# A change to a kernel

A Trainium2 kernel in raw Bass. Each change is traced through the code before it is run; then its result is given, and at the end why.

## The inputs

From the reference program:

~~~python
kernel_name = 'mk_conv_preact_d4_conv_nchw8_8ea6ff'
~~~

The reference program's inputs, by name, type and shape:

~~~text
x: float32 [8192, 8, 16, 16]
L0_conv_core0: float32 [1, 8, 8, 8]
L0_conv_core1: float32 [8, 16, 16, 8]
L0_conv_core2: float32 [8, 16, 16, 1]
L0_conv_bias: float32 [8, 16, 16]
L1_conv_lin_w: float32 [8, 8, 9]
L1_conv_lin_b: float32 [8, 8]
L1_conv_gamma: float32 [8]
L1_conv_beta: float32 [8]
L3_conv_lin_w: float32 [8, 8, 9]
L3_conv_lin_b: float32 [8, 8]
L3_conv_gamma: float32 [8]
L3_conv_beta: float32 [8]
~~~

## The kernel

This version passes the check below. Parts that the changes do not touch are left out, as marked.

~~~python
import concourse.bass as bass
from concourse import mybir
from contextlib import ExitStack
F32 = mybir.dt.float32
F16 = mybir.dt.float16
ALU = mybir.AluOpType
ACT = mybir.ActivationFunctionType
P = 128
C, H, W = 8, 16, 16
HW = H * W
FEAT = C * HW
CH = C * H
# ... lines 13 to 15 left out
BANK = 512
# ... lines 17 to 20 left out
CONV_SCALE = 64.0
BLUR_SCALE = 256.0
STAT = 6
TAPS = 9
class Tile:
# ... lines 26 to 31 left out
    def times(self, k, c=0):
        return k * self.base + c if self.loop is None else self.loop * (4 * k) + (k * self.base + c)
    def place(self, ring):
        return self.base % ring
def need(engine, semaphore, value):
    if not isinstance(value, int) or value > 0:
        engine.wait_ge(semaphore, value)
# ... lines 39 to 58 left out
def build_tt_matrix(nc, core0, core1, core2, diag8, w_hi, w_lo):
    half = H // 2
    k = RANK * half
    with ExitStack() as ctx:
# ... lines 63 to 68 left out
        ps = [ctx.enter_context(nc.psum_tensor(f"tt_ps{i}", [P, BANK], F32)) for i in range(8)]
# ... lines 70 to 79 left out
        def place(w, n2, mh, q):
            v = w.rearrange("p (m g) (n k) -> p m g n k", g=2, k=W)
            return v[:, 4 * q:4 * q + 4, mh, :, n2]
# ... lines 83 to 90 left out
        def _(pe):
            pe.wait_ge(cores_in, 32)
            for mh in range(2):
                for n1 in range(H):
                    bank = ps[2 * mh + n1 // 8]
# ... lines 96 to 102 left out
            for i, (n2, mh, q) in enumerate(steps):
                if i >= 8:
                    pe.wait_ge(lo_done, i - 7)
                nc.tensor.matmul(ps[i % 8][:], d[:, n2].rearrange("p a b -> p (a b)"),
# ... lines 107 to 109 left out
        def _(act):
            for i, (n2, mh, q) in enumerate(steps):
                act.wait_ge(w_bank, i + 1)
                nc.scalar.activation(place(w_hi, n2, mh, q), ps[i % 8][:].rearrange("p (m n) -> p m n", m=4),
                                     ACT.Copy, scale=TT_SCALE).then_inc(hi_done, 1)
        @block.vector
        def _(dve):
            dve.wait_ge(diag_in, 16 * (half + 1))
            dve.tensor_tensor(d[:], c2[:].unsqueeze(2).broadcast_to([k, W, half, W]),
                              dg[:].unsqueeze(1).unsqueeze(3).broadcast_to([k, W, half, W]), ALU.mult).then_inc(d_done, 1)
            for mh in range(2):
                for g in range(2):
                    dve.wait_ge(a_banks, 2 * mh + g + 1)
                    dve.tensor_copy(a[:, mh, :, :, 8 * g:8 * g + 8],
                                    ps[2 * mh + g][0:k].rearrange("p (a m n) -> p m n a", a=8, m=C)).then_inc(a_done, 1)
            for i, (n2, mh, q) in enumerate(steps):
                dve.wait_ge(hi_done, i + 1)
                dve.scalar_tensor_tensor(place(w_lo, n2, mh, q), ps[i % 8][:].rearrange("p (m n) -> p m n", m=4),
                                         TT_SCALE, place(w_hi, n2, mh, q), ALU.mult, ALU.subtract).then_inc(lo_done, 1)
def build_conv_matrix(nc, layer, lin_w, shift, c_hi, c_lo):
    with (
        nc.sbuf_tensor(f"{layer}_cv_w", [CH, C, 3, 3], F32) as w,
        nc.sbuf_tensor(f"{layer}_cv_shift", [CH, 3, H], F32) as sh,
        nc.sbuf_tensor(f"{layer}_cv_sum", [CH, 3, C, H], F32) as total,
        nc.sbuf_tensor(f"{layer}_cv_part", [CH, 3, C, H], F32) as part,
        nc.semaphore(f"{layer}_cv_in") as cv_in,
        nc.semaphore(f"{layer}_cv_step") as cv_step,
        nc.Block() as block,
    ):
# ... lines 139 to 145 left out
        def _(dve):
            done = 0
            def tap(out, kh, j):
                return dve.tensor_tensor(out[:, j], w[:, :, kh, 2 - j].unsqueeze(2).broadcast_to([CH, C, H]),
                                         sh[:, kh].unsqueeze(1).broadcast_to([CH, C, H]), ALU.mult)
            dve.wait_ge(cv_in, 16 * (C + 1))
            for kh in range(3):
                for j in range(3):
                    tap(part if kh else total, kh, j).then_inc(cv_step, 1)
                    done += 1
                if kh:
                    dve.wait_ge(cv_step, done)
                    dve.tensor_tensor(total[:], total[:], part[:], ALU.add).then_inc(cv_step, 1)
                    done += 1
                    dve.wait_ge(cv_step, done)
            flat = total[:].rearrange("p j c h -> p (j c h)")
            dve.tensor_scalar(c_hi, flat, CONV_SCALE, None, ALU.mult).then_inc(cv_step, 1)
            done += 1
            dve.wait_ge(cv_step, done)
            dve.scalar_tensor_tensor(c_lo, flat, CONV_SCALE, c_hi, ALU.mult, ALU.subtract).then_inc(cv_step, 1)
def build_blur_matrix(nc, blur, b_hi, b_lo, ident, ident16):
    with (
        nc.sbuf_tensor("bl_f", [P, 2 * HW], F32) as f,
        nc.semaphore("bl_in") as bl_in,
        nc.semaphore("bl_hi") as bl_hi,
        nc.semaphore("bl_lo") as bl_lo,
        nc.Block() as block,
    ):
# ... lines 174 to 177 left out
        def _(dve):
            dve.wait_ge(bl_in, 16)
            dve.tensor_scalar(b_hi, f[:], BLUR_SCALE, None, ALU.mult).then_inc(bl_hi, 1)
            dve.wait_ge(bl_hi, 1)
            dve.scalar_tensor_tensor(b_lo, f[:], BLUR_SCALE, b_hi, ALU.mult, ALU.subtract).then_inc(bl_lo, 1)
            dve.tensor_copy(ident16, ident).then_inc(bl_lo, 1)
def batch_norm_factors(nc, layer, tiles, stats, lin_b, gamma, beta, factor, offset):
    with ExitStack() as ctx:
# ... lines 186 to 196 left out
        ps = ctx.enter_context(nc.psum_tensor(f"{layer}_bn_ps", [P, 2, BANK], F32))
# ... lines 198 to 205 left out
        step = ctx.enter_context(nc.semaphore(f"{layer}_bn_step"))
# ... lines 207 to 221 left out
        def _(pe):
            pe.wait_ge(ones_done, 1)
            pe.wait_ge(means, 1)
            nc.tensor.matmul(ps[:, 0, 0:C], ones[:], mean[:], start=True, stop=True).then_inc(mean_sum, 1)
            pe.wait_ge(spread, 1)
            nc.tensor.matmul(ps[:, 1, 0:C], ones[:], dev[:], start=True, stop=True).then_inc(var_sum, 1)
        @block.vector
        def _(dve):
            done = 0
            def then_wait(instruction):
                nonlocal done
                instruction.then_inc(step, 1)
                done += 1
                dve.wait_ge(step, done)
# ... lines 236 to 240 left out
            then_wait(dve.tensor_reduce(bias[:], lb[:].rearrange("p i o -> p o i"), mybir.AxisListType.X, ALU.add))
            dve.wait_ge(mean_sum, 1)
            then_wait(dve.tensor_copy(mean[:], ps[:, 0, 0:C]))
            then_wait(dve.tensor_tensor(dev[:], mv[:, :, 0], mean[:], ALU.subtract))
            then_wait(dve.tensor_tensor(dev[:], dev[:], dev[:], ALU.mult))
            dve.tensor_tensor(dev[:], dev[:], mv[:, :, 1], ALU.add).then_inc(spread, 1)
            dve.wait_ge(var_sum, 1)
            dve.tensor_scalar(dev[:], ps[:, 1, 0:C], BN_EPS, None, ALU.add).then_inc(var_ready, 1)
            dve.wait_ge(root_done, 2)
            then_wait(dve.tensor_tensor(factor, gm[:], root[:], ALU.mult))
            then_wait(dve.tensor_tensor(mean[:], mean[:], bias[:], ALU.add))
            then_wait(dve.tensor_tensor(bias[:], bias[:], mean[:], ALU.subtract))
            then_wait(dve.tensor_tensor(bias[:], bias[:], factor, ALU.mult))
            then_wait(dve.tensor_tensor(offset, bias[:], bt[:], ALU.add))
def pass_1(nc, tiles, x, tt_bias, w_hi, w_lo, c_hi, c_lo, ident, x1_out_d, y1_out_d, stats_d):
    with ExitStack() as ctx:
        def sb(name, shape, dt=F32):
            return ctx.enter_context(nc.sbuf_tensor(name, shape, dt))
        def sem(name):
            return ctx.enter_context(nc.semaphore(name))
        xs = sb("p1_x", [P, 2, FEAT])
        xhat = sb("p1_xhat", [P, FEAT])
# ... lines 263 to 281 left out
        tt_ps = [ctx.enter_context(nc.psum_tensor(f"p1_tt{i}", [P, BANK], F32)) for i in range(2)]
# ... lines 283 to 290 left out
        xhat_done = sem("p1_xhat_done")
# ... lines 292 to 304 left out
        conv_done = sem("p1_conv_done")
# ... lines 306 to 314 left out
        def _(sp):
            sp.dma_start(bias[:], tt_bias.broadcast_to([P, FEAT])).then_inc(bias_in, 16)
            sp.dma_start(xs[:, 0], x[0]).then_inc(x_in[0], 16)
            sp.dma_start(xs[:, 1], x[1]).then_inc(x_in[1], 16)
            def slot(t):
# ... lines 320 to 323 left out
                if exists(t + 2, tiles):
                    sp.dma_start(xs[:, t.place(2)], x[t.times(1, 2)]).then_inc(x_in[t.place(2)], 16)
# ... lines 326 to 334 left out
        def _(pool):
# ... lines 336 to 339 left out
            def root_x(t):
                pool.wait_ge(x_moments, t.times(1, 1))
                pool.tensor_tensor(x_var[:], x_mv[:, :, 1], eps[:], ALU.add).then_inc(x_vared, 1)
                pool.wait_ge(x_vared, t.times(1, 1))
                pool.tensor_tensor(x_rstd[:], x_var[:], power[:], ALU.pow).then_inc(x_rooted, 1)
            def root_x1(t, g):
                pool.wait_ge(x1_moments, t.times(4, g + 1))
                pool.tensor_tensor(x1_var[:, g:g + 1], x1_mv[:, g, 1:2], eps[:, g:g + 1], ALU.add).then_inc(x1_vared, 1)
                pool.wait_ge(x1_vared, t.times(4, g + 1))
                pool.tensor_tensor(x1_rstd[:, g:g + 1], x1_var[:, g:g + 1], power[:, g:g + 1], ALU.pow).then_inc(x1_rooted, 1)
            def slot(t):
                cur, nxt = exists(t, tiles), exists(t + 1, tiles)
                if nxt:
                    root_x(t + 1)
                if cur:
                    root_x1(t, 1)
                    root_x1(t, 2)
                if nxt:
                    pool.wait_ge(xhat_done, t.times(1, 2))
                    pool.tensor_tensor(xs[:, (t + 1).place(2)], xs[:, (t + 1).place(2)], bias[:], ALU.add).then_inc(x_biased, 1)
                if cur:
                    root_x1(t, 3)
                if nxt:
# ... lines 363 to 365 left out
        def _(pe):
            def transposes(out, source, free_sem, free, done):
                for j in range(4):
                    need(pe, free_sem, free(j))
# ... lines 370 to 372 left out
            def tt(t, n):
                need(pe, x1_done, t.times(4, n - 1))
# ... lines 375 to 381 left out
            def slot(t):
                cur, nxt = exists(t, tiles), exists(t + 1, tiles)
                if cur:
                    for n in range(1, 4):
                        tt(t, n)
                if nxt:
                    pe.wait_ge(xhat_done, t.times(1, 2))
                    transposes(tr_ps, lambda k: xhat[:, P * k:P * k + P], tr1_lo, lambda j: t.times(4, j - 3), tr0)
                    tt(t + 1, 0)
                if cur:
                    pe.wait_ge(x1hat_done, t.times(4, 4))
                    transposes(tr_ps, lambda k: blocks_of(x1hat[:])[:, :, k], tr0_lo,
                               lambda j: t.times(4, j + 5 if nxt else j + 1), tr1)
                    for n in range(4):
                        need(pe, y1_done, t.times(4, n - 1))
# ... lines 397 to 405 left out
                        last.then_inc(conv_done, 1)
            slots(pe, slot, -1, 1, tiles - 3, tiles - 1)
        @block.scalar
        def _(act):
            def slot(t):
                cur, nxt = exists(t, tiles), exists(t + 1, tiles)
                if nxt:
                    for j in range(4):
                        act.wait_ge(tr0, t.times(4, 4 + j + 1))
                        act.activation(xT_hi[:, 4 * j:4 * j + 4, :], tr_ps[j][:].rearrange("p (k b) -> p k b", k=4),
                                       ACT.Copy).then_inc(tr0_hi, 1)
                if cur:
                    for j in range(4):
                        act.wait_ge(tr1, t.times(4, j + 1))
                        act.activation(x1T_hi[:, 4 * j:4 * j + 4, :], tr_ps[j][:].rearrange("p (k b) -> p k b", k=4),
                                       ACT.Copy).then_inc(tr1_hi, 1)
                    need(act, y1_stored, t.times(16))
                    need(act, y1_stats, t.times(1))
                    for n in range(4):
                        act.wait_ge(conv_done, t.times(4, n + 1))
                        act.activation(y1[:, 4 * n:4 * n + 4, :], cv_ps[n % 2][:].rearrange("p (k b) -> p k b", k=4),
                                       ACT.Copy, scale=1.0 / CONV_SCALE).then_inc(y1_done, 1)
            slots(act, slot, -1, 1, tiles - 3, tiles - 1)
        @block.vector
        def _(dve):
            def stats_x(t):
                dve.wait_ge(x_in[t.place(2)], loaded(t, 2))
                for g in range(GROUPS):
                    dve.bn_stats(x_st[:, g, :], group(xs[:, t.place(2)], g))
# ... lines 435 to 438 left out
            def norm_x(t):
                dve.wait_ge(x_rooted, t.times(1, 1))
                need(dve, tr0, t.times(4))
                for g in range(GROUPS):
                    last = dve.tensor_scalar(group(xhat[:], g), group(xs[:, t.place(2)], g), x_mv[:, g, 0:1],
                                             x_rstd[:, g:g + 1], ALU.subtract, ALU.mult)
                last.then_inc(xhat_done, 1)
            def residual(t, g):
                if g == 0:
                    dve.wait_ge(x_biased, t.times(1, 1))
                    need(dve, x1_stored, t.times(16))
                dve.wait_ge(tt_done, t.times(4, g + 1))
                dve.scalar_tensor_tensor(group(x1[:], g), tt_ps[g % 2][:], 1.0 / TT_SCALE, group(xs[:, t.place(2)], g),
                                         ALU.mult, ALU.add).then_inc(x1_done, 1)
# ... lines 453 to 456 left out
            def norm_x1(t, g):
                dve.wait_ge(x1_rooted, t.times(4, g + 1))
                if g == 0:
                    need(dve, tr1, t.times(4))
                dve.tensor_scalar(group(x1hat[:], g), group(x1[:], g), x1_mv[:, g, 0:1], x1_rstd[:, g:g + 1],
                                  ALU.subtract, ALU.mult).then_inc(x1hat_done, 1)
            def low(t, j, lo, hi, hi_done, lo_done):
                dve.wait_ge(hi_done, t.times(4, j + 1))
                dve.tensor_tensor(lo[:, 4 * j:4 * j + 4, :], tr_ps[j][:].rearrange("p (k b) -> p k b", k=4),
                                  hi[:, 4 * j:4 * j + 4, :], ALU.subtract).then_inc(lo_done, 1)
            def slot(t):
                cur, nxt = exists(t, tiles), exists(t + 1, tiles)
                if nxt:
                    stats_x(t + 1)
                if cur:
                    residual(t, 1)
                if nxt:
                    norm_x(t + 1)
                if cur:
# ... lines 476 to 479 left out
                if nxt:
                    for j in range(4):
                        low(t + 1, j, xT_lo, xT_hi, tr0_hi, tr0_lo)
                if cur:
                    norm_x1(t, 3)
                if nxt:
                    residual(t + 1, 0)
                if cur:
                    for j in range(4):
                        low(t, j, x1T_lo, x1T_hi, tr1_hi, tr1_lo)
                if nxt:
                    norm_x1(t + 1, 0)
                if cur:
                    dve.wait_ge(y1_done, t.times(4, 4))
                    need(dve, st_stored, t.times(16))
                    for c in range(C):
                        last = dve.bn_stats(y_st[:, c, :], y1[:, :, H * c:H * c + H])
                    last.then_inc(y1_stats, 1)
            slots(dve, slot, -1, 1, tiles - 3, tiles - 1)
def pass_2(nc, tiles, x1_d, y1_d, factor, offset, b_hi, b_lo, c_hi, c_lo, ident, ident16, x3_d, y3_d, stats_d):
    CG = C // 2
    UNIT = CG * P
    with ExitStack() as ctx:
        def sb(name, shape, dt=F32):
            return ctx.enter_context(nc.sbuf_tensor(name, shape, dt))
        def sem(name):
            return ctx.enter_context(nc.semaphore(name))
        def pair(name):
            return [sem(f"{name}0"), sem(f"{name}1")]
        xs = sb("p2_x", [P, 4, FEAT])
        ys = sb("p2_y", [P, 2, W, CH])
        relu = sb("p2_relu", [P, FEAT])
        xhat = sb("p2_xhat", [P, FEAT])
        x3 = sb("p2_x3", [P, FEAT])
        x3hat = sb("p2_x3hat", [P, FEAT])
        mask = sb("p2_mask", [P, 2, 2, C, P])
        m_hi, m_lo = sb("p2_m_hi", [P, 2, 2, C, P], F16), sb("p2_m_lo", [P, 2, 2, C, P], F16)
        q_hi, q_lo = sb("p2_q_hi", [P, 2, 2, C, P], F16), sb("p2_q_lo", [P, 2, 2, C, P], F16)
        sq = sb("p2_sq", [P, 2, C, P])
        fsq = sb("p2_fsq", [P, 4, UNIT])
        var = sb("p2_var", [P, 4, UNIT])
        weight = sb("p2_weight", [P, 4, UNIT])
        step = sb("p2_step", [P, 4, UNIT])
        over = sb("p2_over", [P, 2, C, P], F16)
        x3T_hi, x3T_lo = sb("p2_x3T_hi", [P, W, P], F16), sb("p2_x3T_lo", [P, W, P], F16)
        y3 = sb("p2_y3", [P, W, CH])
        y_st = sb("p2_y_st", [P, C, STAT])
        st = [sb(f"p2_st{i}", [P, GROUPS, STAT]) for i in range(2)]
        mv = [sb(f"p2_mv{i}", [P, GROUPS, 2]) for i in range(2)]
        ve = [sb(f"p2_ve{i}", [P, GROUPS]) for i in range(2)]
        rstd = [sb(f"p2_rstd{i}", [P, GROUPS]) for i in range(2)]
        nmean = [sb(f"p2_nmean{i}", [P, GROUPS]) for i in range(2)]
        shift = [sb(f"p2_shift{i}", [P, GROUPS]) for i in range(2)]
        power = sb("p2_power", [P, GROUPS])
        eps = sb("p2_eps", [P, GROUPS])
        minus = sb("p2_minus", [P, GROUPS])
        def banks(name, dt=F32):
            return [ctx.enter_context(nc.psum_tensor(f"p2_{name}{i}", [P, 2048 // (4 if dt == F32 else 2)], dt)) for i in range(2)]
        f_ps, q_ps = banks("f"), banks("q")
        ps = banks("a") + banks("b")
        ps = ps[2:] + ps[:2]
        rows_ps = [bank[:].bitcast(F16) for bank in ps[2:]]
        x_in = [sem(f"p2_x_in{i}") for i in range(4)]
        y_in = pair("p2_y_in")
        power_set = sem("p2_power_set")
        relu_done = sem("p2_relu_done")
        x2_done = sem("p2_x2_done")
        moments, negated, vared = pair("p2_moments"), pair("p2_negated"), pair("p2_vared")
        powered, rooted = pair("p2_powered"), pair("p2_rooted")
        xhat_done = sem("p2_xhat_done")
        tr_mask = sem("p2_tr_mask")
        mask_in = sem("p2_mask_in")
        m_hi_done, sq_done, q_hi_done = pair("p2_m_hi"), pair("p2_sq"), pair("p2_q_hi")
        m_lo_done, q_lo_done = pair("p2_m_lo"), pair("p2_q_lo")
        f_done, q_done = sem("p2_f"), sem("p2_q")
        fsq_done, var_done, diff_done = sem("p2_fsq"), sem("p2_var"), sem("p2_diff")
        weight_done, step_done, mask_done = sem("p2_weight"), sem("p2_step"), sem("p2_mask")
        over_done = sem("p2_over")
        tr_over = sem("p2_tr_over")
        x3_done = sem("p2_x3_done")
        x3hat_done = sem("p2_x3hat_done")
        tr_x3, x3_hi_done, x3_lo_done = sem("p2_tr_x3"), sem("p2_x3_hi"), sem("p2_x3_lo")
        conv_done, y3_done = sem("p2_conv"), sem("p2_y3_done")
        y3_stats = sem("p2_y3_stats")
        x3_stored, y3_stored, st_stored = sem("p2_x3_stored"), sem("p2_y3_stored"), sem("p2_st_stored")
# ... lines 565 to 567 left out
        def part(buf, i, cg, half=None):
            if half is None:
                return buf[:, i, :, CG * cg:CG * cg + CG, :]
            return buf[:, i, half, CG * cg:CG * cg + CG, :]
        def flat(ap):
            return ap.rearrange("p c b -> p (c b)")
        @block.sync
        def _(sp):
            sp.dma_start(xs[:, 0], x1_d[0]).then_inc(x_in[0], 16)
            sp.dma_start(ys[:, 0].rearrange("p w k -> p (w k)"), y1_d[0]).then_inc(y_in[0], 16)
            def slot(t):
                f = t + 3
                if exists(f, tiles):
                    need(sp, relu_done, t.times(1, 2))
                    sp.dma_start(ys[:, f.place(2)].rearrange("p w k -> p (w k)"), y1_d[f.times(1)]).then_inc(y_in[f.place(2)], 16)
                if exists(t - 1, tiles):
                    sp.wait_ge(x3_done, t.times(2))
                if exists(f, tiles):
                    sp.dma_start(xs[:, f.place(4)], x1_d[f.times(1)]).then_inc(x_in[f.place(4)], 16)
                if exists(t - 1, tiles):
                    sp.dma_start(x3_d[t.times(1, -1)], x3[:]).then_inc(x3_stored, 16)
                if exists(t - 2, tiles):
                    sp.wait_ge(y3_done, t.times(4, -4))
                    sp.dma_start(y3_d[t.times(1, -2)], y3[:].rearrange("p w k -> p (w k)")).then_inc(y3_stored, 16)
                    sp.wait_ge(y3_stats, t.times(1, -1))
                    sp.dma_start(stats_d[t.times(1, -2)], y_st[:].rearrange("p c s -> p (c s)")).then_inc(st_stored, 16)
            slots(sp, slot, -2, 3, tiles - 4, tiles + 1)
            sp.wait_ge(x3_stored, 16 * tiles)
            sp.wait_ge(y3_stored, 16 * tiles)
            sp.wait_ge(st_stored, 16 * tiles)
        @block.gpsimd
        def _(pool):
            pool.memset(power[:], -0.5).then_inc(power_set, 1)
            pool.memset(eps[:], GN_EPS).then_inc(power_set, 1)
            pool.memset(minus[:], -1.0).then_inc(power_set, 1)
            pool.wait_ge(power_set, 3)
            def root(t, i):
                pool.wait_ge(moments[i], t.times(1, 1))
                pool.tensor_tensor(ve[i][:], mv[i][:, :, 1], eps[:], ALU.add).then_inc(vared[i], 1)
                pool.tensor_tensor(nmean[i][:], mv[i][:, :, 0], minus[:], ALU.mult).then_inc(negated[i], 1)
                pool.wait_ge(vared[i], t.times(1, 1))
                pool.tensor_tensor(rstd[i][:], ve[i][:], power[:], ALU.pow).then_inc(powered[i], 1)
                pool.wait_ge(negated[i], t.times(1, 1))
                pool.wait_ge(powered[i], t.times(1, 1))
                pool.tensor_tensor(shift[i][:], nmean[i][:], rstd[i][:], ALU.mult).then_inc(rooted[i], 1)
            def update(t, it, cg):
                for o in range(2):
                    u = 4 * it + 2 * cg + o
                    m = flat(part(mask, t.place(2), cg, o))
                    pool.wait_ge(step_done, t.times(8, u + 1))
                    pool.tensor_tensor(m, m, step[:, u % 4, :], ALU.add).then_inc(mask_done, 1)
            def lows(t, it, cg):
                pool.wait_ge(m_hi_done[it], t.times(2, cg + 1))
                pool.tensor_tensor(part(m_lo, it, cg), part(mask, t.place(2), cg), part(m_hi, it, cg), ALU.subtract).then_inc(m_lo_done[it], 1)
                pool.wait_ge(q_hi_done[it], t.times(2, cg + 1))
# ... lines 623 to 651 stand in the diff
            def unit(t, it, cg, o):
                u = 4 * it + 2 * cg + o
                blocks = [(h, v) for v in range(3) for h in range(2)]
                need(pe, fsq_done, t.times(8, u - 1))
                need(pe, diff_done, t.times(8, u - 1))
                for bank, hi, lo, hi_done, lo_done, done in ((f_ps, m_hi, m_lo, m_hi_done, m_lo_done, f_done),
                                                           (q_ps, q_hi, q_lo, q_hi_done, q_lo_done, q_done)):
                    if done is q_done:
                        need(pe, var_done, t.times(8, u - 1))
                    pe.wait_ge(hi_done[it], t.times(2, cg + 1))
                    for h, v in blocks:
                        if (h, v) == (0, 2):
                            pe.wait_ge(lo_done[it], t.times(2, cg + 1))
                        a = (b_hi, b_lo, b_hi)[v][:, h, P * o:P * o + P]
                        last = nc.tensor.matmul(bank[o][:], a, flat(part(lo if v == 2 else hi, it, cg, h)),
                                                start=(h, v) == blocks[0], stop=(h, v) == blocks[-1])
                    last.then_inc(done, 1)
            def slot(t):
                cur, nxt, prv, old = (exists(t + k, tiles) for k in (0, 1, -1, -2))
                if cur:
                    unit(t, 0, 0, 0)
                    unit(t, 0, 0, 1)
                if prv:
                    for j in range(2):
                        if old:
                            pe.wait_ge(x3_lo_done, t.times(4, j - 5))
                        pe.wait_ge(over_done, t.times(2, j - 1))
                        for k in range(8):
                            last = nc.tensor.transpose(rows_ps[j][:, P * k:P * k + P], over[:, k % 2, CG * j + k // 2, :], ident16)
                        last.then_inc(tr_over, 1)
                if cur:
                    unit(t, 0, 1, 0)
                    unit(t, 0, 1, 1)
                if nxt:
                    pe.wait_ge(xhat_done, t.times(1, 2))
                    for j in range(4):
                        if j >= 2 and prv:
                            pe.wait_ge(x3_done, t.times(2, j - 3))
                        elif old:
                            pe.wait_ge(x3_lo_done, t.times(4, j - 7))
                        else:
                            need(pe, mask_in, t.times(4, j + 1))
                        cg, half = j // 2, j % 2
                        for k in range(CG):
                            c = CG * cg + k
                            last = nc.tensor.transpose(ps[j][:, P * k:P * k + P], xhat[:, HW * c + P * half:HW * c + P * half + P], ident)
                        last.then_inc(tr_mask, 1)
                if old:
                    for n in range(4):
                        if nxt:
                            pe.wait_ge(mask_in, t.times(4, n + 5))
# ... lines 703 to 705 left out
                        for i, (w_in, j0, j1) in enumerate(steps):
# ... lines 707 to 709 left out
                            for v, (a, b) in enumerate(((x3T_hi, c_hi), (x3T_hi, c_lo), (x3T_lo, c_hi))):
                                last = nc.tensor.matmul(ps[n][:, at:at + P * (j1 - j0)], a[:, w_in, :], b[:, P * j0:P * j1],
                                                        start=(i == 0 and v == 0), stop=(i == len(steps) - 1 and v == 2),
                                                        skip_group_check=True)
                        last.then_inc(conv_done, 1)
                if cur:
                    unit(t, 1, 0, 0)
                    unit(t, 1, 0, 1)
                if prv:
                    pe.wait_ge(x3hat_done, t.times(1))
                    for j in range(4):
                        if old:
                            pe.wait_ge(y3_done, t.times(4, j - 7))
                        elif nxt:
                            pe.wait_ge(mask_in, t.times(4, j + 5))
                        for k in range(4):
                            last = nc.tensor.transpose(ps[j][:, P * k:P * k + P], blocks_of(x3hat[:])[:, :, 4 * j + k], ident)
                        last.then_inc(tr_x3, 1)
                if cur:
                    unit(t, 1, 1, 0)
                    unit(t, 1, 1, 1)
            slots(pe, slot, -2, 3, tiles - 4, tiles + 1)
        @block.scalar
        def _(act):
            def fsquare(t, it, cg, o):
                u = 4 * it + 2 * cg + o
                act.wait_ge(f_done, t.times(8, u + 1))
                need(act, var_done, t.times(8, u - 3))
                act.activation(fsq[:, u % 4, :], f_ps[o][:], ACT.Square, scale=1.0 / BLUR_SCALE).then_inc(fsq_done, 1)
            def weigh(t, it, cg, o):
                u = 4 * it + 2 * cg + o
                act.wait_ge(var_done, t.times(8, u + 1))
                need(act, step_done, t.times(8, u - 3))
                act.activation(weight[:, u % 4, :], var[:, u % 4, :], ACT.Exp, scale=-10.0).then_inc(weight_done, 1)
            def highs(t, it, cg):
                if it:
                    act.wait_ge(mask_done, t.times(8, 2 * cg + 2))
                    need(act, q_done, t.times(8, 2 * cg - 2))
                else:
                    act.wait_ge(mask_in, t.times(4, 2 * cg + 2))
                    need(act, q_done, t.times(8, 2 * cg - 6))
                act.activation(part(m_hi, it, cg), part(mask, t.place(2), cg), ACT.Copy).then_inc(m_hi_done[it], 1)
                need(act, q_lo_done[1 - it], t.times(2, cg + 1 if it else cg - 1))
                act.activation(sq[:, :, CG * cg:CG * cg + CG, :], part(mask, t.place(2), cg), ACT.Square).then_inc(sq_done[it], 1)
                act.wait_ge(sq_done[it], t.times(2, cg + 1))
                act.activation(part(q_hi, it, cg), sq[:, :, CG * cg:CG * cg + CG, :], ACT.Copy).then_inc(q_hi_done[it], 1)
            def normalise(t, i, out, source, done):
                act.wait_ge(rooted[i], t.times(1, 1))
                for g in range(GROUPS):
                    last = act.activation(group(out, g), group(source, g), ACT.Identity, bias=shift[i][:, g:g + 1],
                                          scale=rstd[i][:, g:g + 1])
# ... lines 761 to 775 stand in the diff
                    weigh(t, 0, 1, 0)
                    weigh(t, 0, 1, 1)
                if nxt:
# ... lines 779 to 791 stand in the diff
                        last = act.activation(relu[:, HW * c:HW * c + HW].rearrange("b (h w) -> b h w", w=W),
# ... lines 793 to 820 stand in the diff
            def norm_stats(t, i, source):
                for g in range(GROUPS):
                    dve.bn_stats(st[i][:, g, :], group(source, g))
                dve.drain()
                for g in range(GROUPS):
                    last = dve.bn_aggr(mv[i][:, g, :], st[i][:, g, :])
                last.then_inc(moments[i], 1)
            def differences(t, it, cg, o):
                u = 4 * it + 2 * cg + o
                m = flat(part(mask, t.place(2), cg, o))
                dve.wait_ge(fsq_done, t.times(8, u + 1))
                dve.scalar_tensor_tensor(step[:, u % 4, :], f_ps[o][:], 1.0 / BLUR_SCALE, m, ALU.mult, ALU.subtract).then_inc(diff_done, 1)
                dve.wait_ge(q_done, t.times(8, u + 1))
                need(dve, weight_done, t.times(8, u - 3))
                dve.scalar_tensor_tensor(var[:, u % 4, :], q_ps[o][:], 1.0 / BLUR_SCALE, fsq[:, u % 4, :], ALU.mult, ALU.subtract).then_inc(var_done, 1)
            def weighted(t, it, cg, o):
                u = 4 * it + 2 * cg + o
                dve.wait_ge(weight_done, t.times(8, u + 1))
                dve.wait_ge(diff_done, t.times(8, u + 1))
                dve.scalar_tensor_tensor(step[:, u % 4, :], weight[:, u % 4, :], 1.0, step[:, u % 4, :], ALU.min, ALU.mult).then_inc(step_done, 1)
            def threshold(t, cg):
                need(dve, tr_over, t.times(2, cg - 1))
                dve.wait_ge(mask_done, t.times(8, 4 + 2 * cg + 2))
                dve.tensor_scalar(over[:, :, CG * cg:CG * cg + CG, :], part(mask, t.place(2), cg), 0.5, None,
# ... lines 845 to 853 stand in the diff
                    weighted(t, 0, 0, 0)
                    weighted(t, 0, 0, 1)
                if prv:
                    need(dve, x3_stored, t.times(16, -16))
                    for j in range(2):
                        dve.wait_ge(tr_over, t.times(2, j - 1))
                        dve.tensor_tensor(x3[:, 1024 * j:1024 * j + 1024], rows_ps[j],
                                          xs[:, (t - 1).place(4), 1024 * j:1024 * j + 1024], ALU.add).then_inc(x3_done, 1)
# ... lines 862 to 903 stand in the diff
        nc.sbuf_tensor("p3_x", [P, 4, FEAT], F32) as xs,
        nc.sbuf_tensor("p3_y", [P, 4, W, CH], F32) as ys,
        nc.sbuf_tensor("p3_relu", [P, 4, FEAT], F32) as relu,
        ExitStack() as ctx,
    ):
        x_in = [ctx.enter_context(nc.semaphore(f"p3_x_in{i}")) for i in range(4)]
        y_in = [ctx.enter_context(nc.semaphore(f"p3_y_in{i}")) for i in range(4)]
        stored = [ctx.enter_context(nc.semaphore(f"p3_stored{i}")) for i in range(4)]
        relu_done = ctx.enter_context(nc.semaphore("p3_relu_done"))
        out_done = ctx.enter_context(nc.semaphore("p3_out_done"))
        block = ctx.enter_context(nc.Block())
        @block.sync
        def _(sp):
            for t in range(2):
                sp.dma_start(xs[:, t], x3_d[t]).then_inc(x_in[t], 16)
                sp.dma_start(ys[:, t].rearrange("p w k -> p (w k)"), y3_d[t]).then_inc(y_in[t], 16)
            def slot(t):
                f = t + 2
                if exists(f, tiles):
                    need(sp, out_done, t.times(1, -1))
                    sp.dma_start(xs[:, f.place(4)], x3_d[f.times(1)]).then_inc(x_in[f.place(4)], 16)
                    sp.dma_start(ys[:, f.place(4)].rearrange("p w k -> p (w k)"), y3_d[f.times(1)]).then_inc(y_in[f.place(4)], 16)
                sp.wait_ge(out_done, t.times(1, 1))
                sp.dma_start(out[t.times(1)], relu[:, t.place(4)]).then_inc(stored[t.place(4)], 16)
            slots(sp, slot, 0, 4, tiles - 3, tiles - 1)
            for i in range(4):
                sp.wait_ge(stored[i], 16 * (tiles // 4))
        @block.scalar
        def _(act):
            def slot(t):
                act.wait_ge(y_in[t.place(4)], loaded(t, 4))
                if t.loop is not None or t.base >= 4:
                    act.wait_ge(stored[t.place(4)], loaded(t - 4, 4))
                for c in range(C):
                    last = act.activation(relu[:, t.place(4), HW * c:HW * c + HW].rearrange("b (h w) -> b h w", w=W),
                                          ys[:, t.place(4), :, H * c:H * c + H].rearrange("b w h -> b h w"),
                                          ACT.Relu, bias=offset[:, c:c + 1], scale=factor[:, c:c + 1])
# ... lines 941 to 943 left out
        def _(dve):
            def slot(t):
                dve.wait_ge(x_in[t.place(4)], loaded(t, 4))
                dve.wait_ge(relu_done, t.times(1, 1))
                dve.tensor_tensor(relu[:, t.place(4)], relu[:, t.place(4)], xs[:, t.place(4)], ALU.add).then_inc(out_done, 1)
            slots(dve, slot, 0, 4, tiles - 3, tiles - 1)
def program(nc, tiles, a, out):
# ... lines 951 to 956 left out
    with ExitStack() as ctx:
        def sb(name, shape, dt=F32):
            return ctx.enter_context(nc.sbuf_tensor(name, shape, dt))
# ... lines 960 to 964 left out
        with (
            nc.sbuf_tensor("tt_hi", [P, BLOCKS, FEAT], F16) as w_hi,
            nc.sbuf_tensor("tt_lo", [P, BLOCKS, FEAT], F16) as w_lo,
# ... lines 968 to 972 left out
        x3_d, y3_d, st3_d = dram("x3_rows", (tiles, P, FEAT)), dram("y3_rows", (tiles, P, FEAT)), dram("y3_stats", (tiles, P, C * STAT))
# ... lines 974 to 981 left out
def load_identity(nc, identity, ident):
    with nc.semaphore("ident_in") as ident_in, nc.Block() as block:
# ... lines 984 to 1014 left out
def kernel(**inputs):
# ... lines 1016 to 1022 left out
    given.update(constants())
# ... lines 1024 to 1032 left out
~~~

## The check

Each version is built for the chip and then run in the instruction-level simulator with its race detector on. The run must end, and the outputs must be finite and agree with the reference within bounds. A version can fail by a data race, a semaphore race, a deadlock, NaN or inf, wrong values, a read of memory that it has not written, or a refusal by the build. The simulator fills memory that was never written with NaN and refuses most reads of bytes that still belong to an earlier tile.

## Change 1, to the kernel above

~~~diff
--- before.py
+++ after.py
@@ -623,29 +623,28 @@
                 pool.tensor_tensor(part(q_lo, it, cg), sq[:, :, CG * cg:CG * cg + CG, :], part(q_hi, it, cg), ALU.subtract).then_inc(q_lo_done[it], 1)
             def slot(t):
                 cur, nxt, prv, far = (exists(t + k, tiles) for k in (0, 1, -1, 2))
+                f = t + 2
                 if cur:
                     update(t, 0, 0)
                     lows(t, 1, 0)
                     update(t, 0, 1)
                 if prv:
                     root(t - 1, 1)
+                if cur:
+                    lows(t, 1, 1)
                 if nxt:
                     lows(t + 1, 0, 0)
-                if cur:
-                    lows(t, 1, 1)
-                if nxt:
-                    lows(t + 1, 0, 1)
                 if far:
-                    f = t + 2
                     pool.wait_ge(relu_done, f.times(1, 1))
                     pool.wait_ge(x_in[f.place(4)], loaded(f, 4))
                     pool.tensor_tensor(xs[:, f.place(4)], xs[:, f.place(4)], relu[:], ALU.add).then_inc(x2_done, 1)
                 if cur:
                     update(t, 1, 0)
+                    update(t, 1, 1)
+                if nxt:
+                    lows(t + 1, 0, 1)
                 if far:
                     root(f, 0)
-                if cur:
-                    update(t, 1, 1)
             slots(pool, slot, -2, 3, tiles - 4, tiles + 1)
         @block.tensor
         def _(pe):
@@ -761,15 +760,16 @@
                 last.then_inc(done, 1)
             def slot(t):
                 cur, nxt, prv, far, old = (exists(t + k, tiles) for k in (0, 1, -1, 2, -2))
+                f = t + 2
                 if cur:
                     fsquare(t, 0, 0, 0)
-                if nxt:
-                    need(act, tr_mask, t.times(4, 4))
-                    normalise(t + 1, 0, xhat[:], xs[:, (t + 1).place(4)], xhat_done)
-                if cur:
                     fsquare(t, 0, 0, 1)
                     weigh(t, 0, 0, 0)
                     weigh(t, 0, 0, 1)
+                if nxt:
+                    need(act, tr_mask, t.times(4, 4))
+                    normalise(t + 1, 0, xhat[:], xs[:, (t + 1).place(4)], xhat_done)
+                if cur:
                     fsquare(t, 0, 1, 0)
                     fsquare(t, 0, 1, 1)
                     highs(t, 1, 0)
@@ -779,13 +779,20 @@
                     highs(t + 1, 0, 0)
                 if cur:
                     highs(t, 1, 1)
-                if nxt:
-                    highs(t + 1, 0, 1)
+                if old:
+                    need(act, y3_stored, t.times(16, -32))
+                    need(act, y3_stats, t.times(1, -2))
+                    for n in range(4):
+                        act.wait_ge(conv_done, t.times(4, n - 7))
+                        act.activation(y3[:, 4 * n:4 * n + 4, :], ps[n][:].rearrange("p (k b) -> p k b", k=4),
+                                       ACT.Copy, scale=1.0 / CONV_SCALE).then_inc(y3_done, 1)
                 if prv:
                     need(act, tr_x3, t.times(4, -4))
                     normalise(t - 1, 1, x3hat[:], x3[:], x3hat_done)
+                if cur:
+                    fsquare(t, 1, 0, 0)
+                    fsquare(t, 1, 0, 1)
                 if far:
-                    f = t + 2
                     act.wait_ge(y_in[f.place(2)], loaded(f, 2))
                     need(act, x2_done, f.times(1))
                     for c in range(C):
@@ -793,28 +800,21 @@
                                               ys[:, f.place(2), :, H * c:H * c + H].rearrange("b w h -> b h w"),
                                               ACT.Relu, bias=offset[:, c:c + 1], scale=factor[:, c:c + 1])
                     last.then_inc(relu_done, 1)
-                if old:
-                    need(act, y3_stored, t.times(16, -32))
-                    need(act, y3_stats, t.times(1, -2))
-                    for n in range(4):
-                        act.wait_ge(conv_done, t.times(4, n - 7))
-                        act.activation(y3[:, 4 * n:4 * n + 4, :], ps[n][:].rearrange("p (k b) -> p k b", k=4),
-                                       ACT.Copy, scale=1.0 / CONV_SCALE).then_inc(y3_done, 1)
-                if cur:
-                    fsquare(t, 1, 0, 0)
-                    fsquare(t, 1, 0, 1)
-                    weigh(t, 1, 0, 0)
-                    weigh(t, 1, 0, 1)
+                if cur:
+                    fsquare(t, 1, 1, 0)
                 if prv:
                     for j in range(4):
                         act.wait_ge(tr_x3, t.times(4, j - 3))
                         act.activation(x3T_hi[:, 4 * j:4 * j + 4, :], ps[j][:].rearrange("p (k b) -> p k b", k=4),
                                        ACT.Copy).then_inc(x3_hi_done, 1)
                 if cur:
-                    fsquare(t, 1, 1, 0)
                     fsquare(t, 1, 1, 1)
+                    weigh(t, 1, 0, 0)
+                    weigh(t, 1, 0, 1)
                     weigh(t, 1, 1, 0)
                     weigh(t, 1, 1, 1)
+                if nxt:
+                    highs(t + 1, 0, 1)
             slots(act, slot, -2, 3, tiles - 4, tiles + 1)
         @block.vector
         def _(dve):
@@ -845,9 +845,11 @@
                                   ALU.is_gt).then_inc(over_done, 1)
             def slot(t):
                 cur, nxt, prv, far, old = (exists(t + k, tiles) for k in (0, 1, -1, 2, -2))
+                f = t + 2
                 if cur:
                     differences(t, 0, 0, 0)
                 if prv:
+                    threshold(t - 1, 0)
                     threshold(t - 1, 1)
                 if cur:
                     differences(t, 0, 0, 1)
@@ -862,42 +864,41 @@
                 if cur:
                     differences(t, 0, 1, 0)
                     differences(t, 0, 1, 1)
+                if nxt:
+                    for j in range(4):
+                        dve.wait_ge(tr_mask, t.times(4, j + 5))
+                        dve.tensor_scalar(flat(part(mask, (t + 1).place(2), j // 2, j % 2)), ps[j][:], 0.0, 1.0,
+                                          ALU.max, ALU.min).then_inc(mask_in, 1)
+                if cur:
                     weighted(t, 0, 1, 0)
                     weighted(t, 0, 1, 1)
                 if prv:
                     dve.wait_ge(x3_done, t.times(2))
                     norm_stats(t - 1, 1, x3[:])
-                if nxt:
-                    for j in range(4):
-                        dve.wait_ge(tr_mask, t.times(4, j + 5))
-                        dve.tensor_scalar(flat(part(mask, (t + 1).place(2), j // 2, j % 2)), ps[j][:], 0.0, 1.0,
-                                          ALU.max, ALU.min).then_inc(mask_in, 1)
-                if far:
-                    f = t + 2
-                    dve.wait_ge(x2_done, f.times(1, 1))
-                    norm_stats(f, 0, xs[:, f.place(4)])
-                if cur:
-                    differences(t, 1, 0, 0)
-                    differences(t, 1, 0, 1)
-                    weighted(t, 1, 0, 0)
-                    weighted(t, 1, 0, 1)
                 if old:
                     dve.wait_ge(y3_done, t.times(4, -4))
                     need(dve, st_stored, t.times(16, -32))
                     for c in range(C):
                         last = dve.bn_stats(y_st[:, c, :], y3[:, :, H * c:H * c + H])
                     last.then_inc(y3_stats, 1)
+                if cur:
+                    differences(t, 1, 0, 0)
+                    differences(t, 1, 0, 1)
+                    differences(t, 1, 1, 0)
                 if prv:
                     for j in range(4):
                         dve.wait_ge(x3_hi_done, t.times(4, j - 3))
                         dve.tensor_tensor(x3T_lo[:, 4 * j:4 * j + 4, :], ps[j][:].rearrange("p (k b) -> p k b", k=4),
                                           x3T_hi[:, 4 * j:4 * j + 4, :], ALU.subtract).then_inc(x3_lo_done, 1)
                 if cur:
-                    differences(t, 1, 1, 0)
-                    threshold(t, 0)
                     differences(t, 1, 1, 1)
+                    weighted(t, 1, 0, 0)
+                    weighted(t, 1, 0, 1)
                     weighted(t, 1, 1, 0)
                     weighted(t, 1, 1, 1)
+                if far:
+                    dve.wait_ge(x2_done, f.times(1, 1))
+                    norm_stats(f, 0, xs[:, f.place(4)])
             slots(dve, slot, -2, 3, tiles - 4, tiles + 1)
 def pass_3(nc, tiles, x3_d, y3_d, factor, offset, out):
     with (
~~~

### Trace

1. Hunks in order. Pool: `lows(t+1,0,0)` goes after `lows(t,1,1)`; `update(t,1,1)` follows `update(t,1,0)`; `lows(t+1,0,1)` and `root(f,0)` go last. Scalar: `normalise(t+1,0)` goes after four unit instructions; y3 evacuation moves earlier; `fsquare` u4..u7 move before `weigh` u4..u7; `highs(t+1,0,1)` goes last. Vector: `threshold(t,0)` leaves the slot's end and becomes `threshold(t-1,0)` after `differences(t,0,0,0)`; mask fill moves earlier; x3T_lo, y3 statistics and the u4..u7 work are reordered; `norm_stats(f,0)` goes last. Touched, among others: f_ps, q_ps, ps, step, var, weight, mask, over, sq, and their semaphores.

2. Does Vector reach a cycle with Scalar over u4..u7? Diff u7 needs `weight_done` 8t+4, supplied by weigh u0..u3. fsquare u7 needs `var_done` 8t+4, supplied by diff u0..u3. PE u7 needs `fsq_done`, `diff_done` and `var_done` of 8t+6, all supplied before either engine waits on weigh u4. The four slots of fsq and var suffice, so this closes.

3. Does the late `highs(t+1,0,1)` block anything? It needs `mask_in` 4t+8, `q_done` 8t+4 and `q_lo_done[1]` 2t+2 from `lows(t,1,1)`. PE first needs it at u2 of t+1, in a later slot. It closes.

4. Does early mask fill block? `tr_mask` 4t+5..4t+8 comes from PE after u3; PE waits there on `xhat_done` t+2, `x3_lo_done` of an earlier tile and `x3_done` up to 2t, which Vector supplies before the fill. The mask slot (t-1)%2 is free: both thresholds of t-1 waited for `mask_done` up to 8t. It closes.

5. Middle of the slot: Scalar's x3hat normalise needs `rooted[1]`, which Pool gives after update u3, fed by weighted u3 and the x3 statistics, both earlier on Vector. Relu f waits `x2_done` t+2, earlier tiles only. Pool's add waits relu f; Vector's `norm_stats(f,0)` waits last. There is no ring of waits in the printed lines; lines 703 to 705 are left out.

6. Is step still protected? Writer: `dve.scalar_tensor_tensor(step[:, u % 4, :], f_ps[o][:]`, waiting only `fsq_done` 8t+u+1. Last reader of that slot: Pool's `pool.tensor_tensor(m, m, step[:, u % 4, :], ALU.add).then_inc(mask_done, 1)` for unit u-4. The writer itself never waits `mask_done`.
Inside a tile: u4 writes step[0], read by update u0. `highs(t,1,0)` waits `mask_done` 8t+2, PE u4 waits that `m_hi_done[1]`, so u4 and u5 are ordered. u6 and u7 are ordered by `mask_done` 8t+4 in `highs(t,1,1)`.

7. Across tiles, t=1: diff u0 writes step[0], which update u4 of tile 0 reads. That read's increment makes `mask_done` 5. Before the change, `threshold(0,0)` on Vector in slot 0 waited `mask_done` 0+4+2 = 6, covering u4 and u5. After it, that wait stands behind `differences(1,0,0,0)`. Diff u1 is behind it and stays ordered; u0 is exposed.

8. Does another path order it? `fsq_done` 9 needs PE's f matmuls of u0 in tile 1, which wait `m_hi_done[0]` 3 and `m_lo_done[0]` 3. The latter comes from `lows(1,0,0)`, which Pool now issues before `update(0,1,0)`. Scalar before fsquare u0 runs `highs(1,0,1)`: `mask_in` 8, `q_done` 4, `q_lo_done[1]` 2; that last is `lows(0,1,1)`, also before the update. Vector's last wait in slot 0 is `x2_done` 3, from Pool's add, again before the update. PE u7 of tile 0 needs `lows(0,1,1)` only. `rooted[0]`, which follows the updates on Pool, is awaited by Scalar only after fsquare u0 and u1. The q matmuls add q_lo of the same early `lows`. None covers update u4.

9. The same holds for t=2 and for the final tile: Vector has issued weighted u4, but Pool's read of step[0] has no completion wait ahead of the overwrite. The Trainium skill's overview states that engines run independently and synchronise through semaphores, and that unsynced access to the same memory is a hazard.

10. Other reuses: over[cg0] is guarded by `tr_over` 2t-3; sq by `q_lo_done`; rstd[0] by `relu_done` before `x2_done`, `moments` and root. These hold.

11. Weighed: no deadlock found, and the operands keep their forms. The fault is an unordered write by Vector and read by Pool of step[0] at each tile boundary in pass 2. Timing may often keep values right, yet the race detector should report the missing edge first.

Verdict before the run: it fails with a data race (chance of passing: 6 in 100).

### Result

The version failed with a data race.

~~~text
RaceCondition: Single-core race (core 0)
WRITE(p2_step) without proper synchronization with prior op READ(p2_step) which is Pool instruction #743, but this WRITE is only synchronized with Pool instructions through #742.
Prior Instruction I-4965 :  PL TensorTensor wait:S[p2_step]>=5 out=[dt.float32@p2_mask_set:[[4096, 128], [1, 512]]] in=[dt.float32@p2_mask_set:[[4096, 128], [1, 512]], dt.float32@p2_step_set:[[2048, 128], [1, 512]]] op=AluOpType.add  update:S[p2_mask]++1
Current Instruction I-10986 : DVE TensorScalarPtr wait:S[p2_fsq]>=9 out=[dt.float32@p2_step_set:[[2048, 128], [1, 512]]] in=[dt.float32@p2_f0_set:[[512, 128], [1, 512]], 0.00390625, dt.float32@p2_mask_set+2048:[[4096, 128], [1, 512]]] op0=AluOpType.mult reverse0=False op1=AluOpType.subtract reverse1=False apply_transpose=False is_tensor_scalar_addr=False is_scalar_tensor_tensor=True is_tensor_tensor_scan=False negate_second_output=False  update:S[p2_diff]++1
~~~

## Trying a fix

Step 7 found this. Pool read #743 waits `p2_step` 5, hence unit 4 of tile 0; the Vector write waits `p2_fsq` 9, hence unit 0 of tile 1, covered only through #742. The step writer needs `mask_done` 5; a guard in `differences` covers every reuse.

~~~diff
--- before.py
+++ after.py
@@ -829,4 +829,5 @@
                 u = 4 * it + 2 * cg + o
                 m = flat(part(mask, t.place(2), cg, o))
+                need(dve, mask_done, t.times(8, u - 3))
                 dve.wait_ge(fsq_done, t.times(8, u + 1))
                 dve.scalar_tensor_tensor(step[:, u % 4, :], f_ps[o][:], 1.0 / BLUR_SCALE, m, ALU.mult, ALU.subtract).then_inc(diff_done, 1)
~~~

At tile 1, unit 0 the guard asks `mask_done` 5, exactly the increment of the exposed Pool read; tile 0 skips nonpositive counts. The awaited update depends on `weighted` of four units earlier, already issued by Vector, and Pool reaches it without the waiting instruction, so no ring of waits appears. Mask, weight, var and bank reuses recount correctly. The remaining risk is a hidden fault resting on the left-out lines. Chance of passing: 88 in 100.

The patched version passed the check.

The run confirms that the missing edge is closed and that the new wait brings no deadlock; the patched version was not run on a chip. It is a cure: the awaited count is the previous reader's own increment. For units 1 to 7 existing waits already gave that order. Given up is only the overlap of unit 0's overwrite with the previous tile's Pool read, which was the race itself. By the printed waits, placing `threshold(t - 1, 0)` ahead of `differences(t, 0, 0, 0)` would also order it, but that was not run.

## Why change 1 failed

The deciding rule comes from the Trainium skill's overview: engines run independently, so the reader's completion must reach the next writer of the same bytes through a semaphore. In the passing kernel `threshold(t, 0)` ran inside slot t, and its `mask_done` wait of 8t+6 stood on Vector ahead of the next tile's first overwrite. A chip could add a wrong step to the mask; whether timing exposes it is not run.

The trace in hindsight. Step 7 decided it, with step 8 excluding the other paths. The message gives the read's `p2_mask` update only as `++1`, so the count of 5 for `mask_done` comes from the code.

Step 1 is loose in "leaves the slot's end": the call stood between `differences(t, 1, 1, 0)` and `differences(t, 1, 1, 1)`, with two `weighted` calls after that. Step 8's "now issues before" marks no change for `lows(1,0,0)`: Pool issued it before `update(0,1,0)` in the passing kernel too. The conclusion is unaffected.

Step 5 noted left-out lines, and the verdict does not rest on them. The message confirms the missing edge at tile 1; step 9's extension to later tiles follows from the printed waits, with lines 703 to 705 left out, and the failing run did not show it. The patched version showed no second fault.

To carry over. When a wait is moved past an instruction, check whether that wait also protected bytes that the instruction overwrites. Trace every remaining path from the last reader of those bytes to their next writer, including the reader engine's own increments.
